# A change to a kernel

A Trainium2 kernel in raw Bass. Each change is traced through the code before it is run; then its result is given, and at the end why.

## The inputs

From the reference program:

~~~python
kernel_name = 'mk_flamingo_gated_d2_seqx_r4_423b48'
~~~

The reference program's inputs, by name, type and shape:

~~~text
x: float32 [8, 256, 512]
ctx_2048: float32 [8, 256, 512]
mask_BxS2_bk0: bool [8, 256]
g_xattn: float32 [2]
g_ffn: float32 [2]
L0_xattn_ssm_kernel: float32 [32, 512]
L0_xattn_D: float32 [32]
L0_ffn_w1: float32 [1408, 512]
L0_ffn_w2: float32 [1408, 512]
L0_ffn_w3: float32 [512, 1408]
L1_ffn_w1: float32 [2048, 512]
L1_ffn_w2: float32 [2048, 512]
L1_ffn_w3: float32 [512, 2048]
~~~

## The kernel

This version passes the check below. Parts that the changes do not touch are left out, as marked.

~~~python
from contextlib import ExitStack
import concourse.bass as bass
from concourse import mybir
ALU = mybir.AluOpType
ACT = mybir.ActivationFunctionType
F32 = mybir.dt.float32
BF16 = mybir.dt.bfloat16
FP16 = mybir.dt.float16
U8 = mybir.dt.uint8
AX = mybir.AxisListType
P = 128
MAGIC = 1.5 * 2.0 ** 23
QMAX = 127.0
TINY = 1e-5
LN_EPS = 1e-5
NEG = -1e30
USCALE = 256.0
GSIZE = 64
def flamingo_two_layers(nc, x, ctx_in, mask, g_xattn, g_ffn, ssm, dskip, a_w1, a_w2, a_w3, b_w1, b_w2, b_w3, out):
    B, C, L = x.shape
    H = ssm.shape[0]
    E = C // H
    LB = L // P
    HALVES = C // P
    NT = B * HALVES
    FA = a_w1.shape[0]
    FB = b_w1.shape[0]
    JA, JB = FA // P, FB // P
    NPAIR = E * (E + 1) // 2
    PAIR0 = [sum(E - c for c in range(d)) for d in range(E)]
    HB = H * B
    G = 2
    GB = G * B
    STEPS = H // G
    assert L == 512 and C == 256 and E == 8 and FA % P == 0 and FB % 512 == 0
    with ExitStack() as ctx:
        def sb(name, shape, dt=F32):
            return ctx.enter_context(nc.sbuf_tensor(name, shape, dt))
        def sem(name):
            return ctx.enter_context(nc.semaphore(name))
# ... lines 41 to 46 stand in the diff
        stats = sb("stats", [P, NT, 6])
        mv = sb("mv", [P, NT, 2])
        rstd = sb("rstd", [P, NT])
        var_eps = sb("var_eps", [P, NT])
        st0 = sb("st0", [P, 2, 6])
        ag0 = sb("ag0", [P, 2, 2])
        ve0 = sb("ve0", [P, 2])
        rs0 = sb("rs0", [P, 2])
        neg_half = sb("neg_half", [P, NT])
        a_abs = sb("a_abs", [P, 3, JA])
        b_abs = sb("b_abs", [P, 3, JB])
        tot = sb("tot", [P, 8])
        a_mean = sb("a_mean", [P, 4])
        a_inv = sb("a_inv", [P, 4])
        a_fac = sb("a_fac", [P, 4])
        b_fac = sb("b_fac", [P, 4])
        d_sb = sb("d_sb", [H, 1])
        W0 = 3 * JA * L // 2
        S0 = W0
        arena = sb("phase_space", [P, S0 + 27200])
        def view(off, shape, dt=F32):
            n = 1
            for s in shape:
                n *= s
            words = n if dt == F32 else n // 2
            v = arena[:, off:off + words]
            if dt != F32:
                v = v.bitcast(dt)
            if len(shape) == 1:
                return v
            names = "abcd"[:len(shape)]
            return v.rearrange(f"p ({' '.join(names)}) -> p {' '.join(names)}", **dict(zip(names, shape)))
        a_wT = [view(0, [LB, FA], BF16), view(LB * FA // 2, [LB, FA], BF16), view(LB * FA, [JA, L], BF16)]
        qT = view(S0, [LB, HB, E])
        o = S0 + LB * HB * E
        toep = [view(o + s * G * L, [G, L]) for s in range(2)]
        o += 2 * G * L
        NKV = LB * GB * NPAIR
        kv = [view(o + s * NKV, [LB, GB, NPAIR]) for s in range(2)]
        o += 2 * NKV
        y_sb = [view(o + s * NKV, [LB, GB, NPAIR]) for s in range(2)]
        o += 2 * NKV
        prod = view(o, [LB, GB, E * E])
# ... lines 90 to 97 stand in the diff
        c_in = [view(o + s * L, [L]) for s in range(4)]
        o += 4 * L
        xh_l = [view(o + s * L, [L]) for s in range(4)]
        b_wT = [view(S0, [LB, FB], FP16), view(S0 + LB * FB // 2, [LB, FB], FP16),
                view(S0 + LB * FB, [JB, L], FP16)]
        S1 = S0 + 3 * JB * L // 2
        o = S0 + LB * HB * E
        res = [view(o + s * LB * P, [LB, P]) for s in range(2)]
        o += 2 * LB * P
        fa_h = [view(o + s * FA, [FA]) for s in range(2)]
        o += 2 * FA
        fa_t = [view(o + s * FA, [FA]) for s in range(2)]
        o += 2 * FA
        fa_hT = [view(o + s * FA // 2, [JA, P], BF16) for s in range(2)]
        o += FA
        fa_s = [view(o + s * 512, [512]) for s in range(2)]
        o += 2 * 512
        fa_xh = [view(o + s * L, [L]) for s in range(2)]
        o += 2 * L
        fa_q = [view(o + s * L, [L]) for s in range(2)]
        o += 2 * L
        fa_qT = [view(o + s * L // 2, [LB, P], BF16) for s in range(2)]
        o += L
        sm = view(o, [2, 16])
        o += 32
        assert o <= S0 + 27200, o - S0
        o = S1
        at_xh = [view(o + s * L, [L]) for s in range(2)]
        o += 2 * L
        at_xT = [view(o + s * LB * C, [LB, C]) for s in range(2)]
        o += 2 * LB * C
        at_mem = [view(o + s * HALVES * L, [HALVES, L]) for s in range(2)]
        o += 2 * HALVES * L
        at_v = [view(o + s * C, [C]) for s in range(4)]
        o += 4 * C
        at_p = [view(o + s * C, [C]) for s in range(4)]
        o += 4 * C
        at_pT = [view(o + s * C, [HALVES, P]) for s in range(2)]
        o += 2 * C
        mask_u8 = view(o, [B * C // 2], BF16).bitcast(U8)
        o += B * C // 4
        asm = view(o, [2, 16])
        o += 32
        valid = view(o, [B])
        o += B
# ... lines 143 to 148 stand in the diff
        NGX, NGH = L // GSIZE, FB // GSIZE
        o = S1
        fb_h = [view(o + s * FB, [FB]) for s in range(2)]
        o += 2 * FB
        fb_t = [view(o + s * FB, [FB]) for s in range(2)]
        o += 2 * FB
        fb_hT = [[view(o + (2 * s + part) * FB // 2, [JB, P], FP16) for part in range(2)] for s in range(2)]
        o += 2 * FB
        fb_sm = view(o, [2, 16])
        o += 32
        fb_gx = [view(o + s * 4 * NGX, [4, NGX]) for s in range(2)]
        o += 8 * NGX
        fb_gh = [view(o + s * 4 * NGH, [4, NGH]) for s in range(2)]
        o += 8 * NGH
        assert o <= S0 + 27200
        o = 0
        fb_s = [view(o + s * 512, [512]) for s in range(2)]
        o += 2 * 512
        fb_xh = [view(o + s * L, [L]) for s in range(2)]
        o += 2 * L
        fb_q = [view(o + s * L, [L]) for s in range(2)]
        o += 2 * L
        fb_qT = [[view(o + (2 * s + part) * L // 2, [LB, P], FP16) for part in range(2)] for s in range(2)]
        o += 2 * L
        assert o <= W0
        psum = ctx.enter_context(nc.psum_tensor("psum", [P, 8, 512], F32))
        def bank(i):
# ... lines 176 to 181 stand in the diff
        x_t = x.rearrange("b (u p) l -> (b u) p l", p=P)
        c_t = ctx_in.rearrange("b (u p) l -> (b u) p l", p=P)
        out_t = out.rearrange("b (u p) l -> (b u) p l", p=P)
        a_unit = [w.rearrange("(j p) (k c) -> j p k c", p=P, c=P) for w in (a_w1, a_w2)] \
            + [a_w3.rearrange("(k p) (j c) -> j p k c", p=P, c=P)]
        b_unit = [w.rearrange("(j p) (k c) -> j p k c", p=P, c=P) for w in (b_w1, b_w2)] \
            + [b_w3.rearrange("(k p) (j c) -> j p k c", p=P, c=P)]
        def a_dest(w, j):
            return a_wT[w][:, j, :].rearrange("p (k c) -> p k c", c=P) if w == 2 else a_wT[w][:, :, bass.ts(j, P)]
        def b_dest(w, j):
            return b_wT[w][:, j, :].rearrange("p (k c) -> p k c", c=P) if w == 2 else b_wT[w][:, :, bass.ts(j, P)]
        def rounds(eng, count, body):
            body(0, True)
            with eng.Fori(1, count) as i:
                body(i, False)
        def tiles(eng, body, count=NT):
            for k in range(2):
                body(k, k, True)
            with eng.Fori(1, count // 2) as i:
                for k in range(2):
                    body(i * 2 + k, k, False)
        def pipeline(eng, step, start=-1, ahead=2):
            for n in range(start, 4):
                step(n, n % 2, n)
            with eng.Fori(2, (NT - ahead) // 2) as i:
                for k in range(2):
# ... lines 208 to 233 left out
        s_const = sem("constants_set")
# ... lines 235 to 239 left out
        s_rstd = sem("rstd_done")
        s_ctp = sem("context_transposed")
        s_ctcp = sem("context_copied")
        s_xh = sem("xh_ready")
        s_xtp = sem("x_transposed")
        s_xtcp = [sem(f"x_copied{i}") for i in range(2)]
        with nc.Block() as block:
            @block.sync
            def _(sp):
                for i in range(4):
                    sp.dma_start(x_sb[:, 4 * i:4 * i + 4, :],
                                 x_t[4 * i:4 * i + 4].rearrange("n p l -> p n l")).then_inc(s_x[i], 16)
                def load(i, first):
                    for k in range(4):
                        if not first:
                            sp.wait_ge(s_ctp, i * 4 + (k - 3))
                        sp.dma_start(c_in[k], c_t[i * 4 + k]).then_inc(s_c[k], 16)
                rounds(sp, NT // 4, load)
            @block.gpsimd
            def _(pool):
                nc.gpsimd.memset(kpad_sb[:, L:L + P], 0.0).then_inc(s_kz, 1)
                nc.gpsimd.memset(ident[:, :], 0.0).then_inc(s_id, 1)
                nc.gpsimd.memset(ones[:, :], 1.0).then_inc(s_const, 1)
                nc.gpsimd.memset(magic[:, 0:1], MAGIC).then_inc(s_const, 1)
                nc.gpsimd.memset(magic[:, 1:2], -MAGIC).then_inc(s_const, 1)
                nc.gpsimd.memset(neg_half[:, :], -0.5).then_inc(s_const, 1)
# ... lines 266 to 271 stand in the diff
            @block.tensor
            def _(pe):
                pe.wait_ge(s_const, 5)
                def context(i, first):
                    for k in range(4):
                        pe.wait_ge(s_c[k], i * 16 + 16)
                        if not (first and k < 2):
                            pe.wait_ge(s_ctcp, i * 4 + (k - 1))
                        for lb in range(LB):
                            last = nc.tensor.transpose(bank4(k % 2)[:, lb, :], c_in[k][:, lb * P:lb * P + P],
                                                       ident[:, :])
                        last.then_inc(s_ctp, 1)
                def normed(i, first):
                    for k in range(4):
                        pe.wait_ge(s_xh, i * 4 + (k + 1))
                        if not first:
                            pe.wait_ge(s_xtcp[k % 2], i * 2 + (k // 2 - 1))
                        for lb in range(LB):
                            last = nc.tensor.transpose(bank4(2 + k)[:, lb, :], xh_l[k][:, lb * P:lb * P + P],
                                                       ident[:, :])
                        last.then_inc(s_xtp, 1)
                rounds(pe, NT // 4, context)
                rounds(pe, NT // 4, normed)
            x_cols = qT[:, :, :, :].rearrange("p l (h b) e -> p l h b e", b=B)
            def x_out(i, k):
                return x_cols[:, :, (k % 2) * (H // 2):(k % 2 + 1) * (H // 2), i * 2 + k // 2, :]
            def x_from(k):
                return bank4(2 + k).rearrange("p l (h e) -> p l h e", e=E)
            @block.scalar
            def _(act):
# ... lines 302 to 313 left out
                with act.Fori(0, NT // 4) as i:
                    for k in range(4):
                        act.wait_ge(s_ctp, i * 4 + (k + 1))
                        h0 = (k % HALVES) * (H // 2)
                        nc.scalar.activation(ctx_cols[:, :, h0:h0 + H // 2, i * 2 + k // 2, :],
                                             bank4(k % 2).rearrange("p l (h e) -> p l h e", e=E), ACT.Copy
                                             ).then_inc(s_ctcp, 1)
                with act.Fori(0, NT // 4) as i:
                    for k in (1, 3):
                        act.wait_ge(s_xtp, i * 4 + (k + 1))
                        nc.scalar.activation(x_out(i, k), x_from(k), ACT.Copy).then_inc(s_xtcp[1], 1)
# ... lines 325 to 339 left out
                def normed(i, first):
                    for k in range(4):
                        if not first:
                            dve.wait_ge(s_xtp, i * 4 + (k - 3))
                        nc.vector.tensor_scalar(backwards(xh_l[k]),
                                                x_sb[:, i * 4 + k, :].rearrange("p (l c) -> p l c", c=P),
                                                mv[:, i * 4 + k, 0:1], rstd[:, bass.ds(i * 4 + k, 1)],
                                                ALU.subtract, ALU.mult).then_inc(s_xh, 1)
                    for k in (0, 2):
                        dve.wait_ge(s_xtp, i * 4 + (k + 1))
                        nc.vector.tensor_copy(x_out(i, k), x_from(k)).then_inc(s_xtcp[0], 1)
                rounds(dve, NT // 4, normed)
        SUMS = 4
        B0 = STEPS - JA
        PER = -(-JA // SUMS)
        s_tp = [sem(f"toeplitz_loaded{i}") for i in range(2)]
        s_kv = sem("kv_ready")
        s_y = sem("y_summed")
        s_yc = sem("y_copied")
        s_prod = sem("products_ready")
        s_out = sem("heads_done")
        s_w = [sem(f"weight_loaded{i}") for i in range(6)]
        s_abs = sem("abs_summed")
        s_red = sem("abs_reduced")
        s_tot = sem("totals_ready")
# ... lines 365 to 373 stand in the diff
                step(n, n % 2, n)
            with eng.Fori((B0 + 1) // 2, STEPS // 2) as i:
                for k in range(2):
                    step(i * 2 + k, k, STEPS)
        def sum_units(at):
            return [(j, w) for j in range(PER * at, min(JA, PER * at + PER)) for w in range(3)] if at < SUMS else []
        with nc.Block() as block:
            @block.sync
            def _(sp):
                for j in range(JA):
                    for w in range(3):
                        if j >= 2:
                            sp.wait_ge(s_abs, 3 * (j - 2) + w + 1)
                        sp.dma_start(w_in[3 * (j % 2) + w], a_unit[w][j]).then_inc(s_w[3 * (j % 2) + w], 16)
# ... lines 388 to 394 stand in the diff
            @block.gpsimd
            def _(pool):
                def pairs(n, k, first):
                    if not first:
                        pool.wait_ge(s_y, n * (G * LB) - G * LB)
                    for d in range(E):
                        w = E - d
                        last = nc.gpsimd.tensor_tensor(
                            kv[k][:, :, :, PAIR0[d]:PAIR0[d] + w],
                            ctxT[:, :, bass.ds(n * GB, GB), 0:w],
                            ctxT[:, :, bass.ds(n * GB, GB), d:E], ALU.mult)
                    last.then_inc(s_kv, 1)
                tiles(pool, pairs, STEPS)
            @block.tensor
            def _(pe):
                def conv(n, k, at):
                    first = at < 2
                    pe.wait_ge(s_kv, n + 1)
                    pe.wait_ge(s_tp[k], (n // 2 + 1) * 16 if at < STEPS else n * 8 + (16 - 8 * k))
                    for h in range(G):
                        for lo in range(LB):
                            if not (first and k == 0 and h == 0):
                                pe.wait_ge(s_yc, n * (G * LB) + (h * LB + lo + 1 - LB))
                            for li in range(lo + 1):
                                last = nc.tensor.matmul(
                                    bank(lo)[:, 0:B * NPAIR], toep[k][:, h, (LB - 1 - lo + li) * P:(LB - lo + li) * P],
# ... lines 421 to 433 stand in the diff
                        nc.tensor.matmul(bank(4)[:, 0:3], ones[:, :], tot[:, 0:3], start=True, stop=True
                                         ).then_inc(s_tot, 1)
                conv_steps(pe, conv)
            @block.scalar
            def _(act):
                def load_taps(g, k):
                    rows = kpad[bass.ds(g * G, G), :]
                    act.dma_start(toep[k], bass.AP(rows.tensor, rows.offset, [[1, P], [P + L, G], [1, L]])
                                  ).then_inc(s_tp[k], 16)
                def sum_unit(j, w):
                    s = 3 * (j % 2) + w
                    act.wait_ge(s_w[s], 16 * (j // 2 + 1))
# ... lines 446 to 458 stand in the diff
                        for lo in range(LB):
                            u = h * LB + lo
                            act.wait_ge(s_y, n * (G * LB) + (u + 1))
                            if at >= 2 and u == 0:
                                act.wait_ge(s_prod, n - 1)
                            nc.scalar.activation(y_sb[k][:, lo, h * B:(h + 1) * B, :].rearrange("p b c -> p (b c)"),
# ... lines 465 to 478 stand in the diff
                    copies(n, k, at)
                    if at < STEPS:
                        load_taps(n + 2, k)
                load_taps(0, 0)
                load_taps(1, 1)
                for n in range(B0 + 1):
                    step(n, n % 2, n)
                with act.Fori((B0 + 1) // 2, STEPS // 2 - 1) as i:
                    for k in range(2):
                        copies(i * 2 + k, k, STEPS)
                        load_taps(i * 2 + (k + 2), k)
                for n in (STEPS - 2, STEPS - 1):
                    copies(n, n % 2, STEPS)
            @block.vector
            def _(dve):
                def contract(n, k, at):
                    if at == SUMS:
                        dve.wait_ge(s_tot, 1)
                        nc.vector.tensor_scalar(a_mean[:, 0:3], bank(4)[:, 0:3], 1.0 / (FA * L), TINY,
                                                ALU.mult, ALU.max).then_inc(s_mean, 1)
                        dve.wait_ge(s_mean, 1)
                        nc.vector.reciprocal(a_inv[:, 0:3], a_mean[:, 0:3]).then_inc(s_inv, 1)
                        nc.vector.tensor_scalar(a_fac[:, 0:3], a_mean[:, 0:3], 1.0 / QMAX, None, ALU.mult
                                                ).then_inc(s_fac, 1)
                        dve.wait_ge(s_fac, 1)
# ... lines 504 to 509 left out
                    for d in range(E):
                        w = E - d
                        y_d = y_sb[k][:, :, :, PAIR0[d]:PAIR0[d] + w]
                        lo = E * d
                        last = nc.vector.tensor_tensor(prod[:, :, :, lo:lo + (E + 1) * (w - 1) + 1:E + 1],
# ... lines 515 to 521 left out
                                            AX.X, ALU.add).then_inc(s_out, 1)
                conv_steps(dve, contract)
        NCA = [(c, min(512, FA - c)) for c in range(0, FA, 512)]
        GA = [(c, min(4, JA - c)) for c in range(0, JA, 4)]
        f_ve = sem("a_var_eps")
        f_rs = sem("a_rstd")
        s_rp = sem("result_gathered")
        s_rt = sem("result_transposed")
        s_r0 = sem("residual0_done")
        f_s0 = sem("x_stats_steps")
        f_rs0 = sem("x_rstd")
        f_x = sem("a_x_steps")
        f_hs = sem("a_h_steps")
        f_bn = sem("a_bn")
        f_mv = sem("a_mean_var")
        f_q = sem("a_x_rounded")
        f_qt = sem("a_x_transposed")
        f_qe = sem("a_x_copied")
        f_up = sem("a_up_done")
        f_si = sem("a_silu_done")
        f_h = sem("a_h_done")
        f_t = sem("a_h_rounded")
        f_ht = sem("a_h_transposed")
        f_he = sem("a_h_copied")
        f_dn = sem("a_down_done")
        f_r = sem("a_residual_done")
# ... lines 548 to 553 stand in the diff
        with nc.Block() as block:
            @block.gpsimd
            def _(pool):
                with pool.Fori(0, NT // 2) as i:
                    for k in range(2):
                        pool.wait_ge(f_s0, i * 6 + (3 * k + 3))
                        nc.gpsimd.tensor_tensor(rs0[:, k:k + 1], ve0[:, k:k + 1], neg_half[:, 0:1], ALU.pow
                                                ).then_inc(f_rs0, 1)
                rstd_pow(pool, f_ve, f_rs)
            @block.tensor
            def _(pe):
                def turn_x(n, k):
                    pe.wait_ge(f_q, n + 1)
                    if not isinstance(n, int) or n >= 1:
                        pe.wait_ge(f_qe, n)
                    for c in range(LB):
                        last = nc.tensor.transpose(bank4(0)[:, c, :], fa_q[k][:, c * P:c * P + P], ident[:, :])
                    last.then_inc(f_qt, 1)
                def turn_hidden(n, k, g, first):
                    g0, w = GA[g]
                    pe.wait_ge(f_t, n + 1)
                    if not (first and g == 0):
                        pe.wait_ge(f_he, n * NGA + g)
                    for c in range(w):
                        last = nc.tensor.transpose(bank4(1)[:, c, :], fa_t[k][:, (g0 + c) * P:(g0 + c + 1) * P],
                                                   ident[:, :])
                    last.then_inc(f_ht, 1)
                def down(n, k, first):
                    if not first:
                        pe.wait_ge(f_r, n)
                    for g, (g0, w) in enumerate(GA):
                        pe.wait_ge(f_he, n * NGA + (g + 1))
                        for c in range(g0, g0 + w):
                            last = nc.tensor.matmul(bank(6), fa_hT[k][:, c, :], a_wT[2][:, c, :],
                                                    start=(c == 0), stop=(c == JA - 1))
# ... lines 589 to 599 left out
                def turn_result(n, k, first):
# ... lines 601 to 603 left out
                    for lb in range(LB):
                        last = nc.tensor.transpose(bank4(7)[:, lb, :], res[k][:, lb, :], ident[:, :])
# ... lines 606 to 621 left out
                assert NGA == NCH
                pipeline(pe, step, start=-3, ahead=4)
            @block.scalar
            def _(act):
                cols = qT[:, :, :, :].rearrange("p l (h b) e -> p l h b e", b=B)
                def gather(n, b, k, first):
                    if not first:
                        act.wait_ge(s_rt, n - 1)
                    nc.scalar.activation(res[k].rearrange("p l (h e) -> p l h e", e=E),
                                         cols[:, :, k * (H // 2):(k + 1) * (H // 2), b, :], ACT.Copy
                                         ).then_inc(s_rp, 1)
                def round_x(n, k, first):
# ... lines 634 to 636 left out
                    nc.scalar.activation(fa_q[k], fa_xh[k], ACT.Identity, bias=magic[:, 0:1], scale=sm[:, k, 3:4]
                                         ).then_inc(f_q, 1)
                def silu(n, k, c, first):
# ... lines 640 to 643 left out
                    nc.scalar.activation(fa_s[c % 2][:, 0:w], bank(2 + 2 * (c % 2))[:, 0:w], ACT.Silu,
                                         scale=sm[:, k, 4:5]).then_inc(f_si, 1)
                def copy_h(n, k, g):
                    g0, w = GA[g]
                    act.wait_ge(f_ht, n * NGA + (g + 1))
                    nc.scalar.activation(fa_hT[k][:, g0:g0 + w, :], bank4(1)[:, 0:w, :], ACT.Identity,
                                         bias=magic[:, 1:2]).then_inc(f_he, 1)
                def round_h(n, k):
                    act.wait_ge(f_hs, n * 5 + 4)
                    nc.scalar.activation(fa_t[k], fa_h[k], ACT.Identity, bias=magic[:, 0:1], scale=sm[:, k, 8:9]
# ... lines 654 to 678 left out
            def _(dve):
# ... lines 680 to 709 left out
                def copy_x(n, k):
                    dve.wait_ge(f_qt, n + 1)
                    nc.vector.tensor_scalar(fa_qT[k], bank4(0), MAGIC, None, ALU.subtract).then_inc(f_qe, 1)
# ... lines 713 to 765 left out
                        tile_stats(NT - 1)
                        mean_var(dve, f_bn, NT, f_mv, f_ve)
                pipeline(dve, step, start=-3, ahead=4)
        SC = 1.0 / float(L) ** 0.5
        c_mk = sem("mask_loaded")
        c_m01 = sem("mask_01")
        c_neg = sem("mask_neg")
        c_val = sem("valid_rows")
        c_vg = sem("valid_gated")
        c_ve = sem("c_var_eps")
        c_rs = sem("c_rstd")
        c_mem = [sem(f"memory_loaded{i}") for i in range(2)]
        c_xh = sem("c_xh")
        c_xt = sem("c_x_transposed")
        c_xe = sem("c_x_copied")
        c_m = sem("mask_and_max_steps")
        c_ws = sem("row_weight_steps")
        c_bn = sem("c_bn")
        c_mv = sem("c_mean_var")
        c_sc = sem("scores_done")
        c_ex = sem("exp_done")
        c_pt = sem("probs_transposed")
        c_pe = sem("probs_copied")
        c_ro = sem("readout_done")
        c_r = sem("c_residual_done")
        t_red = sem("b_abs_reduced")
        t_tot = sem("b_totals")
        t_fac = sem("b_factors")
        with nc.Block() as block:
            @block.sync
            def _(sp):
# ... lines 797 to 803 stand in the diff
                             .to_broadcast([P, B * C])).then_inc(c_mk, 16)
                def load(i, k, first):
                    if not first:
                        sp.wait_ge(c_ro, i * 2 - 2)
                    sp.dma_start(at_mem[k], ctx_in[i].rearrange("(u p) l -> p u l", p=P)).then_inc(c_mem[k], 16)
                for b in range(2):
                    load(b, b, True)
                    for j in range(HALVES * b, HALVES * b + HALVES):
                        unit(j, j == 0)
                with sp.Fori(1, B // 2) as i:
                    for k in range(2):
                        load(i * 2 + k, k, False)
                        for u in range(HALVES):
                            unit(i * 4 + (k * HALVES + u), False)
            @block.gpsimd
            def _(pool):
                rstd_pow(pool, c_ve, c_rs)
            @block.tensor
            def _(pe):
                ctx_cols = ctxT[:, :, :, :].rearrange("p l (h b) e -> p l h b e", b=B)
                def turn_x(n, k, first):
                    pe.wait_ge(c_xh, n + 1)
                    if not first:
                        pe.wait_ge(c_xe, n - 1)
                    for c in range(LB):
                        last = nc.tensor.transpose(bank4(k)[:, c, :], at_xh[k][:, c * P:c * P + P], ident[:, :])
                    last.then_inc(c_xt, 1)
                def scores(n, k, b, first):
                    pe.wait_ge(c_xe, n + 1)
                    if not first:
                        pe.wait_ge(c_m, n * 2 - 3)
                    dst = bank(2 + k)[:, 0:C].rearrange("p (h e) -> p h e", e=E)
                    for c in range(LB):
                        last = nc.tensor.matmul(dst, at_xT[k][:, c, 0:P], ctx_cols[:, c, :, b, :],
                                                start=(c == 0), stop=(c == LB - 1))
                    last.then_inc(c_sc, 1)
                def turn_p(n, k4, first):
                    pe.wait_ge(c_ex, n + 1)
                    if not first:
                        pe.wait_ge(c_pe, n)
                    for c in range(HALVES):
                        last = nc.tensor.transpose(bank4(4)[:, c, :], at_p[k4][:, c * P:c * P + P], ident[:, :])
                    last.then_inc(c_pt, 1)
                def readout(n, k4, first, loaded):
                    pe.wait_ge(c_pe, n + 1)
                    pe.wait_ge(c_mem[k4 // 2], loaded)
                    if not first:
                        pe.wait_ge(c_r, n - 1)
                    for c in range(HALVES):
                        last = nc.tensor.matmul(bank(5 + k4 % 2), at_pT[k4 % 2][:, c, :], at_mem[k4 // 2][:, c, :],
# ... lines 854 to 864 stand in the diff
                        scores(n, k4 % 2, b, at < 2)
                        turn_w(n, 0, at == 0)
                    if 1 <= at <= NT:
                        turn_p(n - 1, (k4 - 1) % 4, at == 1)
                    if at < NT - 1:
                        turn_x(n + 1, 1 - k4 % 2, at + 1 < 2)
                    if at < NT:
                        turn_w(n, 1, at == 0)
                    if 2 <= at <= NT + 1:
                        readout(n - 2, (k4 - 2) % 4, at <= 3, loaded)
                    if at < NT:
                        turn_w(n, 2, at == 0)
                turn_x(0, 0, True)
                for n in range(4):
                    step(n, n, n // 2, 16, n)
                with pe.Fori(1, NT // 4 - 1) as i:
                    for k4 in range(4):
                        step(i * 4 + k4, k4, i * 2 + k4 // 2, i * 16 + (16 if k4 >= 2 else 0), 5)
# ... lines 883 to 889 stand in the diff
                def copy_x(n, k, first):
                    act.wait_ge(c_xt, n + 1)
                    if not first:
                        act.wait_ge(c_sc, n - 1)
                    nc.scalar.activation(at_xT[k][:, :, 0:P], bank4(k), ACT.Copy).then_inc(c_xe, 1)
                def softmax(n, k4, first):
                    act.wait_ge(c_m, n * 2 + 2)
                    if not first:
                        act.wait_ge(c_pt, n - 3)
                        act.wait_ge(c_ws, n * 2 - 6)
                    nc.scalar.activation(at_p[k4], at_v[k4], ACT.Exp, bias=asm[:, 0, k4:k4 + 1],
                                         accum_out=asm[:, 0, 4 + k4:5 + k4]).then_inc(c_ex, 1)
                def copy_p(n, k, first):
                    act.wait_ge(c_pt, n + 1)
# ... lines 904 to 924 stand in the diff
                with act.Fori(1, NT // 4 - 1) as i:
                    for k4 in range(4):
                        step(i * 4 + k4, k4, 5)
                for n in range(NT - 4, NT + 1):
                    step(n, n % 4, n)
            @block.vector
            def _(dve):
                dve.wait_ge(c_mk, 16)
                nc.vector.tensor_copy(at_m01, mask_u8.rearrange("p (b c) -> p b c", b=B)).then_inc(c_m01, 1)
                dve.wait_ge(c_m01, 1)
                nc.vector.tensor_scalar(at_neg, at_m01, 1.0, -NEG, ALU.subtract, ALU.mult).then_inc(c_neg, 1)
                nc.vector.tensor_reduce(valid, at_m01, AX.X, ALU.max).then_inc(c_val, 1)
                dve.wait_ge(c_val, 1)
                nc.vector.tensor_scalar(valid, valid, gates[:, 1:2], None, ALU.mult).then_inc(c_vg, 1)
                dve.wait_ge(c_vg, 1)
                dve.wait_ge(c_neg, 1)
                def norm(n, k, first):
                    if not first:
                        dve.wait_ge(c_xt, n - 1)
                    nc.vector.tensor_scalar(at_xh[k], x_sb[:, n, :], mv[:, n, 0:1], rstd[:, bass.ds(n, 1)],
                                            ALU.subtract, ALU.mult).then_inc(c_xh, 1)
                def masked(n, k4, b, first):
                    dve.wait_ge(c_sc, n + 1)
                    if not first:
                        dve.wait_ge(c_ex, n - 3)
# ... lines 950 to 969 left out
                def b_sums(n, w):
                    wait_apart(dve, f_w[w], n * 16 + 16)
                    nc.vector.tensor_reduce(b_abs[:, w, bass.ds(n, 1)], b_in[w].rearrange("p a b -> p (a b)"),
# ... lines 973 to 997 left out
                dve.wait_ge(f_wa, 3 * JB)
# ... lines 999 to 1005 left out
        NGB = JB // 4
# ... lines 1007 to 1024 left out
        with nc.Block() as block:
            @block.sync
            def _(sp):
                with sp.Fori(0, NT // 2) as i:
                    for k in range(2):
                        sp.wait_ge(g_r, i * 2 + (k + 1))
                        sp.dma_start(out_t[i * 2 + k], x_sb[:, i * 2 + k, :]).then_inc(g_st[k], 16)
                for k in range(2):
                    sp.wait_ge(g_st[k], 16 * (NT // 2))
            @block.tensor
            def _(pe):
                def turn_x(n, k):
# ... lines 1037 to 1039 left out
                    for c in range(LB):
                        last = nc.tensor.transpose(bank4(0)[:, c, :], fb_q[k][:, c * P:c * P + P], ident[:, :])
# ... lines 1042 to 1051 left out
                def turn_hidden(n, k, g, first):
# ... lines 1053 to 1055 left out
                    for c in range(4):
                        last = nc.tensor.transpose(bank4((1, 7)[g % 2])[:, c, :],
                                                   fb_t[k][:, (4 * g + c) * P:(4 * g + c + 1) * P], ident[:, :])
                    last.then_inc(h_t, 1)
                def down(n, k, first):
                    if not first:
                        pe.wait_ge(g_r, n)
                    for g in range(NGB):
                        pe.wait_ge(h_lo, n * NGB + (g + 1))
                        for c in range(4 * g, 4 * g + 4):
                            for part in range(2):
                                last = nc.tensor.matmul(bank(6), fb_hT[k][part][:, c, :], b_wT[2][:, c, :],
                                                        start=(c == 0 and part == 0), stop=(c == JB - 1 and part == 1))
# ... lines 1069 to 1082 left out
                assert NCB == NGB
                pipeline(pe, step)
            @block.scalar
            def _(act):
                def round_x(n, k):
                    act.wait_ge(g_x, n * 10 + 10)
                    nc.scalar.activation(fb_q[k], fb_q[k], ACT.Identity, bias=magic[:, 0:1]).then_inc(g_q, 1)
                def high_x(n, k):
# ... lines 1091 to 1093 left out
                    nc.scalar.activation(fb_qT[k][0], bank4(0), ACT.Copy).then_inc(g_hi, 1)
                def silu(n, k, c, first):
# ... lines 1096 to 1098 left out
                    nc.scalar.activation(fb_s[c % 2], bank(2 + 2 * (c % 2)), ACT.Silu,
                                         scale=fb_sm[:, k, 2:3]).then_inc(g_si, 1)
                def high_h(n, k, g, first):
# ... lines 1102 to 1104 left out
                    nc.scalar.activation(fb_hT[k][0][:, 4 * g:4 * g + 4, :], bank4((1, 7)[g % 2]), ACT.Copy
                                         ).then_inc(h_hi, 1)
                def round_h(n, k):
                    act.wait_ge(h_x, n * 9 + 9)
                    nc.scalar.activation(fb_t[k], fb_t[k], ACT.Identity, bias=magic[:, 0:1]).then_inc(h_q, 1)
# ... lines 1110 to 1128 left out
            def _(dve):
# ... lines 1130 to 1165 left out
                def low_x(n, k):
                    dve.wait_ge(g_hi, n + 1)
                    nc.vector.tensor_tensor(fb_qT[k][1], bank4(0), fb_qT[k][0], ALU.subtract).then_inc(g_lo, 1)
# ... lines 1169 to 1187 left out
                def low_h(n, k, g):
                    dve.wait_ge(h_hi, n * NGB + (g + 1))
                    nc.vector.tensor_tensor(fb_hT[k][1][:, 4 * g:4 * g + 4, :], bank4((1, 7)[g % 2]),
# ... lines 1191 to 1238 left out
~~~

## The check

Each version is built for the chip and then run in the instruction-level simulator with its race detector on. The run must end, and the outputs must be finite and agree with the reference within bounds. A version can fail by a data race, a semaphore race, a deadlock, NaN or inf, wrong values, a read of memory that it has not written, or a refusal by the build. The simulator fills memory that was never written with NaN and refuses most reads of bytes that still belong to an earlier tile.

## Change 1, to the kernel above

~~~diff
--- before.py
+++ after.py
@@ -41,6 +41,8 @@
         x_sb = sb("x_sb", [P, NT, L])
         ctxT = sb("ctxT", [P, LB, HB, E])
         ident = sb("ident", [P, P])
+        ident_bf = sb("ident_bf", [P, P], BF16)
+        ident_h = sb("ident_h", [P, P], FP16)
         ones = sb("ones", [P, P])
         magic = sb("magic", [P, 2])
         gates = sb("gates", [P, 4])
@@ -90,8 +92,8 @@
         o += LB * GB * E * E
         w_in = [view(o + s * 512, [4, P]) for s in range(6)]
         o += 6 * 512
-        w_rnd = view(o, [4, P])
-        assert o + 512 <= S0 + 27200
+        w_tern = [view(o - (3 - w) * 512, [4, P], BF16) for w in range(3)]
+        assert o <= S0 + 27200
         taps = view(0, [L])[0:H, :]
         kpad_sb = view(L, [L + P])[0:H, :]
         o = S0 + LB * HB * E
@@ -143,6 +145,8 @@
         assert o <= S0 + 27200, o - S0
         b_in = [view(o + s * 512, [4, P]) for s in range(3)]
         o += 3 * 512
+        b_sign = [view(o + s * 256, [4, P], FP16) for s in range(3)]
+        o += 3 * 256
         assert o <= S0 + 27200, o - S0
         at_m01 = view(0, [B, C])
         at_neg = view(B * C, [B, C])
@@ -176,6 +180,8 @@
             return psum[:, i, :]
         def bank4(i):
             return psum[:, i, :].rearrange("p (k c) -> p k c", k=4)
+        def bank8(i, dt):
+            return psum[:, i, :].bitcast(dt).rearrange("p (k c) -> p k c", c=P)
         def backwards(v):
             return bass.AP(v.tensor, v.offset + P - 1, [v.ap[0], [P, LB], [-1, P]])
         kpad = nc.dram_tensor("kpad", [H, P + L], F32, kind="Internal").ap()
@@ -266,6 +272,9 @@
                 pool.wait_ge(s_id, 1)
                 nc.gpsimd.affine_select(out=ident[:, :], in_=ident[:, :], compare_op=ALU.not_equal, fill=1.0,
                                         base=0, pattern=[[-1, P]], channel_multiplier=1).then_inc(s_const, 1)
+                pool.wait_ge(s_const, 5)
+                nc.gpsimd.tensor_copy(ident_bf[:, :], ident[:, :]).then_inc(s_const, 1)
+                nc.gpsimd.tensor_copy(ident_h[:, :], ident[:, :]).then_inc(s_const, 1)
                 pool.wait_ge(s_const, 5)
                 pool.wait_ge(s_ve, 1)
                 nc.gpsimd.tensor_tensor(rstd[:, :], var_eps[:, :], neg_half[:, :], ALU.pow).then_inc(s_rstd, 1)
@@ -365,9 +374,10 @@
         s_mean = sem("a_mean_done")
         s_fac = sem("a_fac_done")
         s_inv = sem("a_inv_done")
+        s_rnd = sem("weight_rounded")
+        s_sgn = sem("weight_clipped")
         s_wtp = sem("weight_transposed")
-        s_rnd = sem("weight_rounded")
-        s_sgn = sem("weight_written")
+        s_wcp = sem("weight_written")
         assert B0 > SUMS and B0 % 2 == 1
         def conv_steps(eng, step):
             for n in range(B0 + 1):
@@ -388,7 +398,7 @@
                 def values(j, first):
                     for w in range(3):
                         if not first:
-                            sp.wait_ge(s_wtp, j * 3 + (w - 2))
+                            sp.wait_ge(s_sgn, j * 3 + (w - 2))
                         sp.dma_start(w_in[w], a_unit[w][j]).then_inc(s_w[w], 16)
                 sp.wait_ge(s_abs, 3 * JA)
                 rounds(sp, JA, values)
@@ -421,13 +431,14 @@
                                     kv[k][:, li, h * B:(h + 1) * B, :].rearrange("p b c -> p (b c)"),
                                     start=(li == 0), stop=(li == lo))
                             last.then_inc(s_y, 1)
-                            if at >= B0 and h * LB + lo in (1, 3, 5):
-                                w = (h * LB + lo) // 2
-                                pe.wait_ge(s_w[w], (n - B0 + 1 + (JA + 1) // 2) * 16)
+                            if at >= B0 and h * LB + lo in (3, 5, 7):
+                                w = (h * LB + lo) // 2 - 1
+                                pe.wait_ge(s_sgn, (n - B0) * 3 + (w + 1))
                                 if at > B0:
-                                    pe.wait_ge(s_rnd, (n - B0) * 3 + (w - 2))
+                                    pe.wait_ge(s_wcp, (n - B0) * 3 + (w - 2))
                                 for c in range(4):
-                                    last = nc.tensor.transpose(bank4(5 + w)[:, c, :], w_in[w][:, c, :], ident[:, :])
+                                    last = nc.tensor.transpose(bank8(5 + w, BF16)[:, c, :], w_tern[w][:, c, :],
+                                                               ident_bf[:, :])
                                 last.then_inc(s_wtp, 1)
                     if at == SUMS:
                         pe.wait_ge(s_red, 3)
@@ -446,13 +457,17 @@
                     nc.scalar.activation(w_in[s], w_in[s], ACT.Abs, accum_out=a_abs[:, w, j:j + 1]).then_inc(s_abs, 1)
                 def round_unit(n, w, at):
                     j = n - B0
-                    act.wait_ge(s_wtp, j * 3 + (w + 1))
-                    if at > B0 or w:
-                        act.wait_ge(s_sgn, j * 3 + w)
-                    nc.scalar.activation(w_rnd, bank4(5 + w), ACT.Identity, bias=magic[:, 0:1], scale=a_inv[:, w:w + 1]
+                    act.wait_ge(s_w[w], (j + 1 + (JA + 1) // 2) * 16)
+                    nc.scalar.activation(w_in[w], w_in[w], ACT.Identity, bias=magic[:, 0:1], scale=a_inv[:, w:w + 1]
                                          ).then_inc(s_rnd, 1)
+                    if at > B0:
+                        act.wait_ge(s_wtp, j * 3 + (w - 2))
                     act.wait_ge(s_rnd, j * 3 + (w + 1))
-                    nc.scalar.activation(a_dest(w, j), w_rnd, ACT.Sign, bias=magic[:, 1:2]).then_inc(s_sgn, 1)
+                    nc.scalar.activation(w_tern[w], w_in[w], ACT.Sign, bias=magic[:, 1:2]).then_inc(s_sgn, 1)
+                def write_unit(n, w):
+                    act.wait_ge(s_wtp, (n - B0) * 3 + (w + 1))
+                    nc.scalar.activation(a_dest(w, n - B0), bank8(5 + w, BF16)[:, 0:4, :], ACT.Copy
+                                         ).then_inc(s_wcp, 1)
                 def copies(n, k, at):
                     units = sum_units(at)
                     for h in range(G):
@@ -465,14 +480,16 @@
                                                  bank(lo)[:, 0:B * NPAIR], ACT.Copy).then_inc(s_yc, 1)
                             for j, w in units[u * len(units) // 8:(u + 1) * len(units) // 8]:
                                 sum_unit(j, w)
-                            if at == B0 and u == 2:
+                            if at == B0 and u == 0:
                                 act.wait_ge(s_inv, 1)
-                            if at >= B0 and u in (2, 4, 6):
-                                round_unit(n, u // 2 - 1, at)
+                            if at >= B0 and u in (0, 2, 4):
+                                round_unit(n, u // 2, at)
+                            if at >= B0 and u in (4, 6, 7):
+                                write_unit(n, (u - 3) // 2 if u < 7 else 2)
                     if at == SUMS - 1:
                         act.wait_ge(s_abs, 3 * JA)
                         for w in range(3):
-                            nc.scalar.activation(w_rnd[:, 0, 0:JA], a_abs[:, w, :], ACT.Copy,
+                            nc.scalar.activation(w_in[5][:, 0, 0:JA], a_abs[:, w, :], ACT.Copy,
                                                  accum_out=tot[:, w:w + 1]).then_inc(s_red, 1)
                             act.wait_ge(s_red, w + 1)
                 def step(n, k, at):
@@ -548,6 +565,7 @@
         f_w = [sem(f"b_unit_loaded{i}") for i in range(3)]
         f_wt = sem("b_unit_transposed")
         f_ws = sem("b_unit_signed")
+        f_wc = sem("b_unit_copied")
         f_wa = sem("b_unit_summed")
         NCH = len(NCA)
         NGA = len(GA)
@@ -797,7 +815,7 @@
                 def unit(j, first):
                     for w in range(3):
                         if not first:
-                            sp.wait_ge(f_wt, j * 3 + (w - 2))
+                            sp.wait_ge(f_ws, j * 3 + (w - 2))
                             sp.wait_ge(f_wa, j * 3 + (w - 2))
                         sp.dma_start(b_in[w], b_unit[w][j]).then_inc(f_w[w], 16)
                 sp.dma_start(mask_u8, mask.rearrange("b c -> (b c)").rearrange("(a n) -> a n", a=1)
@@ -854,11 +872,11 @@
                                                 start=(c == 0), stop=(c == HALVES - 1))
                     last.then_inc(c_ro, 1)
                 def turn_w(j, w, first):
-                    pe.wait_ge(f_w[w], j * 16 + 16)
+                    pe.wait_ge(f_ws, j * 3 + (w + 1))
                     if not (first and w == 0):
-                        pe.wait_ge(f_ws, j * 3 + w)
+                        pe.wait_ge(f_wc, j * 3 + w)
                     for c in range(4):
-                        last = nc.tensor.transpose(bank4(7)[:, c, :], b_in[w][:, c, :], ident[:, :])
+                        last = nc.tensor.transpose(bank8(7, FP16)[:, c, :], b_sign[w][:, c, :], ident_h[:, :])
                     last.then_inc(f_wt, 1)
                 def step(n, k4, b, loaded, at):
                     if at < NT:
@@ -883,7 +901,7 @@
                 for n in range(NT - 4, NT + 2):
                     step(n, n % 4, n // 2, ((n - 2) // 4 + 1) * 16, n)
                 pe.wait_ge(t_red, 1)
-                pe.wait_ge(f_ws, 3 * JB)
+                pe.wait_ge(f_wc, 3 * JB)
                 nc.tensor.matmul(bank(7)[:, 0:3], ones[:, :], tot[:, 4:7], start=True, stop=True).then_inc(t_tot, 1)
             @block.scalar
             def _(act):
@@ -904,21 +922,31 @@
                     if not first:
                         act.wait_ge(c_ro, n - 1)
                     nc.scalar.activation(at_pT[k], bank4(4)[:, 0:HALVES, :], ACT.Copy).then_inc(c_pe, 1)
-                def sign_w(j, w):
+                def sign_w(j, w, first):
+                    act.wait_ge(f_w[w], j * 16 + 16)
+                    if not first:
+                        act.wait_ge(f_wt, j * 3 + (w - 2))
+                    nc.scalar.activation(b_sign[w], b_in[w], ACT.Sign).then_inc(f_ws, 1)
+                def copy_w(j, w):
                     act.wait_ge(f_wt, j * 3 + (w + 1))
-                    nc.scalar.activation(b_dest(w, j), bank4(7), ACT.Sign).then_inc(f_ws, 1)
+                    nc.scalar.activation(b_dest(w, j), bank8(7, FP16)[:, 0:4, :], ACT.Copy).then_inc(f_wc, 1)
                 def step(n, k4, at):
                     k = k4 % 2
                     if at < NT:
-                        sign_w(n, 0)
+                        sign_w(n, 1, at == 0)
+                        copy_w(n, 0)
                     if 1 <= at <= NT:
                         copy_p(n - 1, 1 - k, at - 1 < 2)
                     if at < NT - 1:
                         copy_x(n + 1, 1 - k, at + 1 < 2)
                     if at < NT:
-                        sign_w(n, 1)
+                        sign_w(n, 2, at == 0)
+                        copy_w(n, 1)
                         softmax(n, k4, at < 4)
-                        sign_w(n, 2)
+                        if at < NT - 1:
+                            sign_w(n + 1, 0, False)
+                        copy_w(n, 2)
+                sign_w(0, 0, True)
                 copy_x(0, 0, True)
                 for n in range(4):
                     step(n, n, n)
~~~

### Trace

1. Hunks in order.
- New `ident_bf` (BF16) and `ident_h` (FP16).
- `w_rnd` removed; `w_tern[w]` is a BF16 view at `o - (3 - w) * 512`.
- `b_sign[0..2]`, FP16, 256 words each, after `b_in`.
- `bank8(i, dt)`: a bank as 8 × 128 two-byte elements.
- Pool: wait `s_const` 5, two copies of `ident`, each `s_const` +1.
- New `s_wcp`.
- SP `values` waits on `s_sgn`, not `s_wtp`.
- PE `conv`: transposes at u = 3, 5, 7 from `w_tern` into banks 5 to 7; waits `s_sgn`, `s_wcp`.
- ACT: `round_unit` in place on `w_in[w]`, Sign into `w_tern[w]`; new `write_unit`.
- ACT `copies`: rounds at u = 0, 2, 4, writes at u = 4, 6, 7; dummy output of the sums to `w_in[5]`.
- New `f_wc`; SP `unit` waits on `f_ws`.
- PE `turn_w` reads `b_sign`; final wait on `f_wc`.
- ACT `sign_w`, `copy_w`, new order in `step`.

2. Sizes. H = 32, STEPS = 16, SUMS = 4. B0 = 16 − JA is odd and above 4, so JA is odd, at most 11. Each of the NT steps handles one b unit and the end waits for `3 * JB`, so JB = NT; four loads of four tiles give NT = 16, B = 8, FB = 2048.

3. Space for `b_sign`, in words from S0. S1 offset = 3·16·512/2 = 12288; at_xh 1024, at_xT 2048, at_mem 2048, at_v 1024, at_p 1024, at_pT 512, mask 512, asm 32, valid 8: 20520. With `b_in` 22056, with `b_sign` 22824 ≤ 27200. The identities add 512 bytes per partition, small growth.

4. Identities. `s_const` reaches 5 at `affine_select`; Pool waits for 5 before copying, which orders its read of `ident`. The value then goes to 6 and 7. Can a wait for 5 be met by the wrong increments? The new increments issue only after 5 is reached, so no. Both copies are SBUF to SBUF, legal on GpSimd. Their first readers are in the second and fourth `nc.Block()`; those reads rest on the block boundary, which the arena views, sharing bytes across phases, also need.

5. `w_tern[w]` starts at the end of `w_in` minus (3 − w)·512, which is `w_in[3 + w]`, first 256 words. Is a summing access still live at the first Sign? Loads into slots 3 to 5 are each followed by `sum_unit`'s in-place Abs. ACT passes `act.wait_ge(s_abs, 3 * JA)` at step 3, before step B0 ≥ 5. `values` loads slots 0 to 2 only. Closed.

6. Dummy output `w_in[5][:, 0, 0:JA]` is written after that same `s_abs` wait; each write is followed by `act.wait_ge(s_red, w + 1)`, so all three end before the Sign into `w_tern[2]`. SP's `values` DMAs do not touch slot 5.

7. `round_unit`, j = n − B0. Slots 0 to 2 were loaded for even j, (JA + 1)/2 times; with JA = 11 that is 6, and the wait `(j + 1 + 6) * 16` is 112 at j = 0 and 272 at j = 10, the last load. Identity reads and rewrites `w_in[w]`; Sign waits `s_rnd ≥ 3j + w + 1`. `a_inv` is awaited at u = 0 of step B0, before the first round. SP reloads slot w for unit j after `s_sgn ≥ 3j + w − 2` = 3(j − 1) + w + 1, the Sign of (j − 1, w), the last reader. One load per `s_w[w]` is in flight at a time.

8. `w_tern` reuse: Sign (j, w) waits `s_wtp ≥ 3(j − 1) + w + 1`, the transposes of (j − 1, w). For j = 1, w = 0 that is 1. The increment sits on the last transpose; the Trainium skill, "TensorE: Matmul & The Clock Gate", states that matmuls end in program order. PE waits `s_sgn ≥ 3j + w + 1` before reading.

9. Banks 5 to 7. `write_unit` gets w = 0 at u = 4, (6 − 3)//2 = 1 at u = 6, 2 at u = 7, so `s_wcp` counts 3j + w + 1. PE overwrites bank 5 + w after the copy of (j − 1, w). The copy reads only `[:, 0:4, :]`, the four written chunks. The convolution uses banks 0 to 3, the total bank 4.

10. Deadlock in a step? PE after u = 3 needs Sign w = 0 (ACT u = 0, needing `s_y` of u = 0): available. After u = 5 it needs ACT u = 2; after u = 7 ACT u = 4, where `round_unit` precedes `write_unit`. ACT's write at u = 4 needs PE's transposes after u = 3; at u = 6 those after u = 5; at u = 7 those after u = 7, which need only ACT u = 4 and the previous step's copy. PE's `s_yc` wait at u needs ACT's copy u − 4, which precedes these. In the tail, `copies(n, n % 2, STEPS)` keeps `at > B0`; j ends at JA − 1. No cycle.

11. Operands. The Trainium skill, "PSUM — Partial Sum Buffer", allows transposes to write the input dtype and requires two-byte pairs to fill aligned words: runs of 128, unit step, chunk offsets 256 bytes. ScalarE reads two-byte PSUM legally and writes SBUF. Values −1, 0, 1 are exact in BF16 and FP16, and elementwise rounding commutes with the transpose. A later fp32 matmul into banks 5, 6, 7 opens with `start=True`.

12. `sign_w` order on ACT: (0,0), then per step (n,1), (n,2), (n+1,0), so `f_ws` counts 3j + w + 1; total 48, with (16,0) skipped at at = 15. `first` is True for (0,0), (0,1), (0,2). For (1,0) the wait is `f_wt ≥ 1`, transpose (0,0) of `b_sign[0]`. Copies run (n,0), (n,1), (n,2). PE writes bank 7 for (j,w) after `f_wc ≥ 3j + w`, the previous copy; the final matmul waits for 48. SP reloads `b_in[w]` after `f_ws` and `f_wa` of (j − 1, w), both readers.

13. Cycle in this block? SP order is mask, load(0), units 0, 1, load(1), units 2, 3, then `load(2)` waiting `c_ro ≥ 2` before unit 4. ACT needs unit n + 1 near the end of step n. Unit 4 needs readout(1), in PE step 3, placed after `turn_w(3,1)`; that needs sign (3,1) and copy (3,0), at the head of ACT step 3, before `sign_w(4,0)`. Readout(1) needs `copy_p(1)` (ACT step 2) and residual 0 is not awaited (`at <= 3`). Generally load(i) precedes unit 2i and waits for readout(2i − 3), in PE step 2i − 1, while ACT asks for unit 2i after softmax(2i − 1). PE reaches that readout using only earlier ACT work. i = 7: `c_ro ≥ 12`, readout(11), PE step 13, ACT blocks late in step 13: same pattern.

14. That readout also waits `c_r ≥ n − 1`, the residual two tiles back on DVE. Could DVE block on `b_sums` of unit 2i before that residual? The DVE order (lines 950 to 997) is left out. It is unchanged, and SP's new `f_ws` wait is met earlier in the chain than `f_wt` of the same unit. Sign (j − 1, 2) comes mid ACT step j − 1, needing `copy_x(j)` and PE step j − 1 only up to `turn_x`. PE's `turn_w(n,0)` follows scores(n) and needs sign (n,0), from ACT step n − 1. `copy_w(n,2)` waits on PE's last item of step n, which needs sign (n,2) and copy (n,1), both earlier. No cycle in the printed lines.

15. No fault appears in the printed lines. The riskiest new access is the Sign into `w_tern`, aliasing `w_in[3..5]`, closed by `act.wait_ge(s_abs, 3 * JA)`, the `s_red` waits and the `s_wtp` wait. Remaining doubt lies in the earlier demand for unit n + 1 against the unseen DVE order. The version is expected to pass.

Verdict before the run: it passes the check (chance of passing: 80 in 100).

### Result

The version passed the check.

## Why change 1 passed

A near version failed with a data race:

~~~text
PsumBankConflict: PSUM bank conflict (core 0): Activation READ(psum) and the earlier PE WRITE(psum) both use PSUM bank 7, partitions 0-31, and nothing orders them: the earlier instruction is PE instruction #1465 and engine Activation is only synchronized with PE instructions through #1457.
Prior Instruction I-3869 :  PE Matmult out=[dt.float16@psum_set+8064:[[8192, 128], [1, 128]]] in=[dt.float16@ident_h_set:[[128, 128], [1, 128]], dt.float16@phase_space_set+61904:[[71296, 128], [1, 128]]] start_tensor_calc=True stop_tensor_calc=True is_transpose=True tile_size=(128, 128) tile_position=(0, 0)  update:S[b_unit_transposed]++1
[cut]
~~~

From that version to this one:

~~~diff
--- before.py
+++ after.py
@@ -810,6 +810,4 @@
         t_tot = sem("b_totals")
         t_fac = sem("b_factors")
-        def sign_place(w):
-            return bank8((7, 7, 4)[w], FP16)[:, (0, 4, 4)[w]:(4, 8, 8)[w], :]
         with nc.Block() as block:
             @block.sync
@@ -876,8 +874,8 @@
                 def turn_w(j, w, first):
                     pe.wait_ge(f_ws, j * 3 + (w + 1))
-                    if not first:
-                        pe.wait_ge(f_wc, j * 3 + (w - 2))
+                    if not (first and w == 0):
+                        pe.wait_ge(f_wc, j * 3 + w)
                     for c in range(4):
-                        last = nc.tensor.transpose(sign_place(w)[:, c, :], b_sign[w][:, c, :], ident_h[:, :])
+                        last = nc.tensor.transpose(bank8(7, FP16)[:, c, :], b_sign[w][:, c, :], ident_h[:, :])
                     last.then_inc(f_wt, 1)
                 def step(n, k4, b, loaded, at):
@@ -932,5 +930,5 @@
                 def copy_w(j, w):
                     act.wait_ge(f_wt, j * 3 + (w + 1))
-                    nc.scalar.activation(b_dest(w, j), sign_place(w), ACT.Copy).then_inc(f_wc, 1)
+                    nc.scalar.activation(b_dest(w, j), bank8(7, FP16)[:, 0:4, :], ACT.Copy).then_inc(f_wc, 1)
                 def step(n, k4, at):
                     k = k4 % 2
~~~

The tightest place is bank 7 in the attention block, which PE writes in `turn_w` and ScalarE reads in `copy_w`. ScalarE issues `sign_w(n, 1, ...)` before `copy_w(n, 0)`, so the `f_ws` wait alone would let PE transpose (n,1) during that copy. `pe.wait_ge(f_wc, j * 3 + w)` holds each transpose until the previous copy has finished.

The near version put w = 0 and w = 1 in the two halves of bank 7 through `sign_place`. On `f_wc` it waited only for `j * 3 + (w - 2)`, the previous unit's copy of the same w, and not at all for j = 0.

The message names the writer, I-3869. Its output `+8064` is 896 past the bank's start at 7168, which is chunk 7. Its input `+61904` is word 30952, which is chunk 3 of `b_sign[1]`. The reader is cut from the message. It is likely `copy_w(0, 0)`: #1457 to #1465 is eight PE instructions, matching `turn_x` plus `turn_w(0, 1)`.

The deciding rule comes from the Trainium skill, "PSUM — Partial Sum Buffer", and the message agrees: two engines in one bank and quadrant collide even at disjoint columns.

In the convolution block each w has its own bank, 5 + w, so `s_wcp` at `w - 2` suffices. Behaviour on the chip is not run.

The trace in hindsight. Step 12 decided it: bank 7 is written "after `f_wc ≥ 3j + w`, the previous copy". Step 15 ranked the `w_tern` alias as riskiest and did not say that this wait guards the whole bank. The near run shows bank 7 was where it broke.

The message confirms the sizes. Its row of 71296 halves gives S0 = 8448 and JA = 11, and its input offset fits step 3's 22056 for `b_sign[0]`.

Step 14 rested on the left-out DVE order. Step 4 rested on the block boundary ordering `ident_bf` and `ident_h`. Step 2 inferred JB = NT. The pass settles these for the simulator only.

To carry over. When narrower data lets several PE transpose results share one PSUM bank, check that each PE write waits for the last ScalarE or VectorE read of that bank, not only of its own columns. A wait on the previous use of the same slot is enough where each slot has a bank to itself; where slots share a bank and quadrant, the earlier reads of the other slots must be ordered before the write too.
